# A change to a kernel

A Trainium2 kernel in raw Bass. Each change is traced through the code before it is run; then its result is given, and at the end why.

## The inputs

From the reference program:

~~~python
kernel_name = 'mk_prb_d1_jaxref_r4_e9b5a7'
_drawn_inputs = setup_inputs
def setup_inputs(seed: int=0):
    np.random.seed(seed)
    _w = jnp.asarray
    def _L0_attn_setup():
        import jax, jax.numpy as jnp
        import numpy as np
        D_MODEL = 256
        N_HEAD = 16
        SEQ = 512
        BATCH = 2
        key = jax.random.key(seed)
        x = jax.random.normal(key, (BATCH, SEQ, D_MODEL), dtype=jnp.float32)
        return {'x': x}
    _L0_attn_in = _L0_attn_setup()
    def _L0_ffn_setup():
        import jax, jax.numpy as jnp
        import numpy as np
        LORA_DIM = 16
        LORA_TOKEN_INDEX = 1
        B, S, D, H = (4, 512, 256, 1024)
        key = jax.random.key(seed)
        ks = jax.random.split(key, 6)
        x = jax.random.normal(ks[0], (B, S, D), dtype=jnp.float32)
        W1 = jax.random.normal(ks[1], (H, D), dtype=jnp.float32) * 0.02
        b1 = jnp.zeros((H,), dtype=jnp.float32)
        W2 = jax.random.normal(ks[2], (D, H), dtype=jnp.float32) * 0.02
        b2 = jnp.zeros((D,), dtype=jnp.float32)
        scale = jnp.asarray(0.001, dtype=jnp.float32)
        return {'x': x, 'W1': W1, 'b1': b1, 'W2': W2, 'b2': b2, 'scale': scale}
    _L0_ffn_in = _L0_ffn_setup()
    _d = {'L0_attn_x': _L0_attn_in['x'], 'L0_ffn_W1': _L0_ffn_in['W1'], 'L0_ffn_b1': _L0_ffn_in['b1'], 'L0_ffn_W2': _L0_ffn_in['W2'], 'L0_ffn_b2': _L0_ffn_in['b2'], 'L0_ffn_scale': _L0_ffn_in['scale']}
    _x0 = _d['L0_attn_x']
    _d['L0_attn_x'] = jax.random.normal(jax.random.fold_in(jax.random.key(seed), 1), (8, 1024, 256), dtype=_x0.dtype)
    del _x0
    return _d
def setup_inputs(seed=0):
    import zlib
    import numpy as np
    out = dict(_drawn_inputs(seed))
    spreads = {'L0_ffn_b1': (0.0, 0.313), 'L0_ffn_b2': (0.0, 0.1)}
    factors = {}
    for name, (base, spread) in spreads.items():
        noise = np.random.default_rng([zlib.crc32(name.encode()), seed]).standard_normal(out[name].shape)
        drawn = base * np.exp(spread * noise) if base else spread * noise
        out[name] = jnp.asarray(drawn.astype(out[name].dtype))
    for name, factor in factors.items():
        out[name] = (out[name] * factor).astype(out[name].dtype)
    return out
~~~

## The kernel

This version passes the check below. Parts that the changes do not touch are left out, as marked.

~~~python
from contextlib import ExitStack
import concourse.bass as bass
from concourse import mybir
FP32 = mybir.dt.float32
FP32R = mybir.dt.float32r
FP16 = mybir.dt.float16
I32 = mybir.dt.int32
ALU = mybir.AluOpType
ACT = mybir.ActivationFunctionType
B, S, D, HID = 8, 1024, 256, 1024
P = 128
HEADS, HD = 16, 16
NT = S // P
DT = D // P
MT = HID // P
BANK = 512
GH = 4
GROUPS = HEADS // GH
VW = 32
QSCALE = 1024.0
EXP_SCALE = HD ** -0.5 / QSCALE ** 2
EPS = 1e-5
CHUNK = 512
TB = CHUNK // P
NLORA = 4
HEAD_ROWS = 4 * HD
SLOTS = [
# ... lines 28 to 37 left out
NS = len(SLOTS)
HALF_DONE = (3, NS - 1)
SEQ = NS * GROUPS
ALL = B * SEQ
RING = 3
assert all(sum(n for _, _, n in segs) == BANK for segs in SLOTS)
assert sum(n for segs in SLOTS for _, _, n in segs) == sum(S - P * kb for kb in range(NT))
def columns(i):
    at = 0
    for kb, q0, n in SLOTS[i]:
        yield kb, q0, n, at, q0 == kb * P
        at += n
DIAG = [sum(c[4] for c in columns(i)) for i in range(NS)]
def masks_before(slot):
    return 2 * (slot // NS * sum(DIAG) + sum(DIAG[:slot % NS]))
PAIRS = SEQ // 2
BETWEEN = {
# ... lines 55 to 57 left out
BEHIND = {
# ... lines 59 to 71 left out
    13: [("ffn2", 1, 0, 18, 24)],
    14: [("ffn2", 1, 1, 0, 6)],
    15: [("ffn2", 1, 1, 6, 12)],
    16: [("ffn2", 1, 1, 12, 18)],
    17: [("ffn2", 1, 1, 18, 24)],
}
FIRST_BETWEEN = {**BETWEEN, 2: [], 3: [("ffn2", 0, 0, 0, 6)]}
FIRST_BEHIND = {
    **BEHIND,
    0: [],
    1: [],
    2: [("ffn1", 0, 0, MT)],
    3: [("ffn2", 0, 0, 6, 12)],
    4: [("ffn2", 0, 0, 12, 18)],
    5: [("ffn2", 0, 0, 18, 24)],
    6: [("ffn2", 0, 1, 0, 6)],
    7: [("ffn2", 0, 1, 6, 12)],
    8: [("ffn2", 0, 1, 12, 18)],
    9: [("ffn2", 0, 1, 18, 24)],
    10: [("ffn1", 1, 0, MT)],
}
def bursts(b):
    return (1, 10) if b else (2, 10)
FFN2_PASSES = 3 * MT
LN_STATS, LN_RSTD, LN_APPLY, TURN_XN, SPLIT_PAIR, ADD_B2 = 2, 3, (3, 4), (4, 6), (8, 9), (17, 17)
SCALE_ODD, ADD_M1, SPLIT_XT, SPLIT_M1, ADD_M2, COPY_V, SPLIT_M2 = 10, 10, 11, 13, 15, 16, (17, 0)
PIECES = 4
XT_USES = 4
EARLY = (4, 4)
GELUS = 4
def early_before(b, c):
    return sum(EARLY) * b + sum(EARLY[:c])
def between(b, p):
    return (BETWEEN if b else FIRST_BETWEEN).get(p, ())
def behind(b, p):
    return (BEHIND if b else FIRST_BEHIND).get(p, ())
def heads_of(g):
    return slice(2 * GH * (g // 2) + g % 2, 2 * GH * (g // 2 + 1), 2)
def _uses():
    pieces = [("xn", 0, u) for u in range(XT_USES)]
    for b in range(B):
        for p in range(PAIRS):
            for what, *key in (*between(b, p), *behind(b, p)):
                if what == "ffn1":
                    pieces += [(what, b, key[0], m) for m in range(*key[1:])]
                elif key[3] == FFN2_PASSES:
                    pieces.append((what, b, *key[:2]))
    bank, had, end = {}, [0, 0], {}
    for piece in pieces:
        at = piece[-1] % 2
        bank[piece] = at, had[at]
        had[at] += 1
        end[piece] = len(end)
    return {piece: (*bank[piece], end[piece]) for piece in bank}
USE = _uses()
assert len(USE) == XT_USES + B * (2 * MT + 2 * DT)
STACK_DMAS = 2 + GH
STORE_DMAS = 3
QUARTERS = P // VW
OUT_DMAS = QUARTERS * DT * 2
def attention_ffn(nc, x, w1t, w2t, b1, b2, scale, out):
    ctx = ExitStack()
    with ctx:
        def sb(name, shape, dt=FP32):
            return ctx.enter_context(nc.sbuf_tensor(name, shape, dt))
        def pb(name, shape):
            return ctx.enter_context(nc.psum_tensor(name, shape, FP32))
        def sem(name):
            return ctx.enter_context(nc.semaphore(name))
        k_dram = nc.dram_tensor("k_dram", [B, HEADS, HD, 2, S], FP16, kind="Internal").ap()
        q_dram = nc.dram_tensor("q_dram", [B, HEADS, HD, 2, 2, S], FP16, kind="Internal").ap()
        xt_dram = nc.dram_tensor("xt_dram", [B, 2, P, NT // 2, DT, QUARTERS, VW], FP32, kind="Internal").ap()
        even_dram = nc.dram_tensor("even_dram", [B, 2 * NLORA, D], FP32, kind="Internal").ap()
# ... lines 145 to 148 left out
        xn = sb("xn", [P, NT, D])
        xt_w2 = sb("xt_w2", [P, DT * S])
        xt = xt_w2[:, :].rearrange("p (t s) -> p t s", t=DT)
# ... lines 152 to 155 left out
        xt_pair = sb("xt_pair", [P, 2, DT, S], FP16)
# ... lines 157 to 164 left out
        even = sb("even", [P, 2 * NLORA, D])
# ... lines 166 to 174 left out
        ident = xn_turned[:, 0, 0, :, :].rearrange("p k r -> p (k r)")
# ... lines 176 to 178 left out
        scores = pb("scores", [P, 2, 2 * BANK])
        o_ps = pb("o_ps", [P, 2, BANK])
        work = pb("work", [P, 2, BANK])
        consts_in, b1_in = sem("consts_in"), sem("b1_in")
        ident_zero, ident_made, v_ones_made = sem("ident_zero"), sem("ident_made"), sem("v_ones_made")
        x_in = [sem(f"x_in{i}") for i in range(4)]
        acc_in, w1_in, w2_in = sem("acc_in"), sem("w1_in"), sem("w2_in")
        turned, turned_out, xt_in = sem("turned"), sem("turned_out"), sem("xt_in")
        stacks_in = [sem("stacks_in0"), sem("stacks_in1")]
        even_out, even_in, out_stored = sem("even_out"), sem("even_in"), sem("out_stored")
        xn_half_ready = sem("xn_half_ready")
        pair_out = [sem(f"pair_out{t}") for t in range(DT)]
        scores_ready, exp_done, masked, pv_done = sem("scores_ready"), sem("exp_done"), sem("masked"), sem("pv_done")
        o_evac = [sem("o_evac0"), sem("o_evac1")]
        work_ready = sem("work_ready")
        work_free = [sem("work_free0"), sem("work_free1")]
        g_split, m2_added, gelu_early = sem("g_split"), sem("m2_added"), sem("gelu_early")
        w1_ready, w2_ready = sem("w1_ready"), sem("w2_ready")
        xn_ready, pair_ready, xt_split, v_ready = sem("xn_ready"), sem("pair_ready"), sem("xt_split"), sem("v_ready")
        o_added, ffn_added, w2_half_free = sem("o_added"), sem("ffn_added"), sem("w2_half_free")
        chain = sem("chain")
        block = ctx.enter_context(nc.Block())
        def x_quarter(eng, b, i):
            blocks = slice(NT // 4 * i, NT // 4 * (i + 1))
            eng.dma_start(xn[:, blocks, :], x[b, :, :].rearrange("(t p) d -> p t d", p=P)[:, blocks, :])\
               .then_inc(x_in[i], 16)
        def acc_quarter(eng, b, j):
            eng.dma_start(acc[VW * j:VW * (j + 1), b % 2, :, :, :],
                          x[b, :, :].rearrange("(a r) (t j c) -> j r t a c", r=VW, t=DT, j=QUARTERS)[j]).then_inc(acc_in, 16)
        def q_part(eng, b, t, part):
            heads = slice(HEADS // DT * t, HEADS // DT * (t + 1))
            eng.dma_start(q_dram[b, heads, :, :, part, :].rearrange("h c a s -> (h c) a s"),
                          xt_pair[:, part, t, :].unsqueeze(1).broadcast_to([P, 2, S])).then_inc(pair_out[t], 16)
        def stacks_half(eng, b, g, h):
            rows = slice(HEAD_ROWS * h, HEAD_ROWS * (h + 1))
            eng.dma_start(q_stack[rows, g % 2, :, :],
                          q_dram[b, heads_of(g), :, :, :, :].rearrange("(u h) c a e s -> h (c a e) u s", h=2)[h])\
               .then_inc(stacks_in[g % 2], 16)
            for u in range(GH // 2):
                eng.dma_start(k_stack[rows, g % 2, u, :],
                              k_dram[b, heads_of(g), :, :, :].rearrange("(u h) c a s -> u h (c a) s", h=2)[u, h]
                              .unsqueeze(1).broadcast_to([2 * HD, 2, S])).then_inc(stacks_in[g % 2], 16)
        @block.sync
        def _(sp):
            def load_x(b):
                for i in range(4):
                    x_quarter(sp, b, i)
            def load_acc(b):
                for j in range(QUARTERS):
                    acc_quarter(sp, b, j)
            def store_acc(b, half, t):
                sp.wait_ge(o_added, 2 * (GROUPS * b + 2 * t + 1) + half + 1)
                sp.wait_ge(ffn_added, 2 * DT * b + DT * half + t + 1)
                rows = slice(BANK // VW * half, BANK // VW * (half + 1))
                for j in range(QUARTERS):
                    sp.dma_start(out[b, :, :].rearrange("(a r) (t j c) -> j r t a c", r=VW, t=DT, j=QUARTERS)[j, :, t, rows, :],
                                 acc[VW * j:VW * (j + 1), b % 2, t, rows, :]).then_inc(out_stored, 16)
            def load_w1():
                sp.dma_start(w1[:, :, :], w1t.rearrange("(t p) h -> p t h", p=P)).then_inc(w1_in, 16)
            def load_w2():
                sp.dma_start(w2, w2t.rearrange("(t p) o -> p t o", p=P)).then_inc(w2_in, 16)
            def store_even(b):
                sp.dma_start(even_dram[b, :, :], xn[1:1 + 4 * NLORA:2, 0, :]).then_inc(even_out, 16)
            def load_even(b):
                sp.wait_ge(even_out, 16 * b + 16)
                sp.dma_start(even[:, :, :], even_dram[b, :, :].partition_broadcast(P)).then_inc(even_in, 16)
            def store_k(b, t):
                heads = slice(HEADS // DT * t, HEADS // DT * (t + 1))
                sp.wait_ge(pair_ready, DT * b + t + 1)
                sp.dma_start(k_dram[b, heads, :, :, :].rearrange("h c a s -> (h c) a s"),
                             xt_pair[:, :, t, :]).then_inc(pair_out[t], 16)
            def store_heads(b, t):
                store_k(b, t)
                for part in range(2):
                    q_part(sp, b, t, part)
            def load_stacks(b, g):
                sp.wait_ge(pair_out[g // 2], 16 * STORE_DMAS * (b + 1))
                for h in range(2):
                    stacks_half(sp, b, g, h)
            def store_turned(b, half):
                sp.wait_ge(turned, 2 * (b - 1) + half + 1)
                sp.dma_start(xt_dram[b, half, :, :, :, :, :].rearrange("p n t k r -> p (n t k r)"),
                             xn_turned[:, :, :, :, :].rearrange("p n t k r -> p (n t k r)")).then_inc(turned_out, 16)
            def load_xt(b, half):
                sp.wait_ge(turned_out, 16 * (2 * (b - 1) + half + 1))
                for t in range(DT):
                    for k in range(QUARTERS):
                        sp.dma_start(xt[VW * k:VW * (k + 1), t, BANK * half:BANK * (half + 1)],
                                     xt_dram[b, half, :, :, t, k, :].rearrange("(i c) n r -> c n i r", i=QUARTERS))\
                          .then_inc(xt_in, 16)
            def scored(slots):
                sp.wait_ge(scores_ready, 2 * slots)
            x_quarter(sp, 0, 0)
            x_quarter(sp, 0, 2)
            load_w1()
            sp.wait_ge(xn_half_ready, 1)
            store_even(0)
            store_k(0, 0)
            q_part(sp, 0, 0, 0)
            sp.wait_ge(pair_out[0], 16 * STORE_DMAS)
            stacks_half(sp, 0, 0, 0)
            load_even(0)
            store_heads(0, 1)
            load_stacks(0, 1)
            sp.wait_ge(xt_split, 1)
            load_w2()
            for b in range(B):
                more = b + 1 < B
                if more:
                    sp.wait_ge(v_ready, GROUPS * (b + 1))
                    load_x(b + 1)
                    sp.wait_ge(w1_ready, b + 1)
                    load_w1()
                if b:
                    store_acc(b - 1, 1, 1)
                scored(SEQ * b + NS)
                load_stacks(b, 2)
                if more:
                    sp.wait_ge(xn_ready, b + 2)
                    store_even(b + 1)
                    store_turned(b + 1, 0)
                    sp.wait_ge(m2_added, b + 1)
                    load_even(b + 1)
                store_acc(b, 0, 0)
                if more:
# ... lines 304 to 309 left out
                if more:
                    store_heads(b + 1, 0)
                    store_heads(b + 1, 1)
                    sp.wait_ge(xt_split, b + 2)
                    load_w2()
                    scored(SEQ * b + 3 * NS)
                    load_stacks(b + 1, 0)
                    if b:
                        sp.wait_ge(out_stored, 16 * OUT_DMAS * b)
                    load_acc(b + 1)
                store_acc(b, 1, 0)
                store_acc(b, 0, 1)
                if more:
                    scored(SEQ * (b + 1))
                    load_stacks(b + 1, 1)
            store_acc(B - 1, 1, 1)
            sp.wait_ge(out_stored, 16 * OUT_DMAS * B)
        @block.gpsimd
        def _(pool):
            pool.memset(ident, 0.0).then_inc(ident_zero, 1)
            pool.memset(v_ones[:, :, :, HD:HD + 1], 1.0)
            pool.memset(v_ones[:, :, :, HD + 1:VW], 0.0).then_inc(v_ones_made, 1)
            pool.wait_ge(ident_zero, 1)
            pool.affine_select(out=ident, in_=ident, compare_op=ALU.not_equal, fill=1.0, base=0,
# ... lines 334 to 345 left out
        def _(act):
            def exps(slot):
                for half in range(2):
                    act.wait_ge(scores_ready, 2 * slot + half + 1)
                    act.activation(probs[:, slot % RING, 2 * half:2 * half + 2, :].rearrange("p h q -> p (h q)"),
                                   scores[:, half, :], ACT.Exp, scale=EXP_SCALE).then_inc(exp_done, 1)
            def copy_v(g):
                act.copy(v_ones[:, :, heads_of(g), 0:HD],
                         xn[:, :, :].rearrange("p t (h d) -> p t h d", h=HEADS)[:, :, heads_of(g), :]).then_inc(v_ready, 1)
            def gelus(b, c):
                for m in range(MT):
                    bank, had, end = USE["ffn1", b, c, m]
                    done = MT * (2 * b + c) + m
                    if m < EARLY[c]:
                        act.wait_ge(work_free[bank], had + 1)
                        act.activation(gelu[:, m % GELUS, :], gelu[:, m % GELUS, :], ACT.Gelu,
                                       bias=b1_sb[:, m:m + 1]).then_inc(gelu_early, 1)
                        continue
                    act.wait_ge(work_ready, end + 1)
                    act.wait_ge(g_split, done + 1 - GELUS)
                    act.activation(gelu[:, m % GELUS, :], work[:, bank, :], ACT.Gelu,
                                   bias=b1_sb[:, m:m + 1]).then_inc(work_free[bank], 1)
            x_quarter(act, 0, 1)
            x_quarter(act, 0, 3)
            act.dma_start(scale_sb[:, :], scale.partition_broadcast(P)).then_inc(consts_in, 16)
            act.dma_start(b1_sb[:, :], b1).then_inc(b1_in, 16)
            for j in range(QUARTERS):
                act.dma_start(b2_sb[VW * j:VW * (j + 1), :, :],
                              b2.rearrange("(t j c) -> j t c", t=DT, j=QUARTERS)[j].partition_broadcast(VW))\
                   .then_inc(consts_in, 16)
                acc_quarter(act, 0, j)
            act.wait_ge(xn_ready, 1)
            act.wait_ge(v_ones_made, 1)
            copy_v(0)
            act.wait_ge(pair_ready, 1)
            q_part(act, 0, 0, 1)
            copy_v(1)
            act.wait_ge(pair_out[0], 16 * STORE_DMAS)
            stacks_half(act, 0, 0, 1)
            copy_v(2)
            copy_v(3)
            exps(0)
            exps(1)
            act.wait_ge(b1_in, 16)
            for b in range(B):
                for p in range(PAIRS):
                    slot = SEQ * b + 2 * p
# ... lines 393 to 398 left out
        def _(pe):
            def bank_for(*piece):
                bank, had, _ = USE[piece]
                if had:
                    pe.wait_ge(work_free[bank], had)
                return bank
            def scores_of(slot):
                b, g, i = slot // SEQ, slot // NS % GROUPS, slot % NS
                if i == 0:
                    pe.wait_ge(stacks_in[g % 2], 16 * STACK_DMAS * (2 * b + g // 2 + 1))
                for half in range(2):
                    if 2 * slot + half >= 2:
                        pe.wait_ge(exp_done, 2 * slot + half - 1)
                    for kb, q0, n, at, _ in columns(i):
                        for h in range(2):
                            rows = slice(HEAD_ROWS * h, HEAD_ROWS * (h + 1))
                            last = pe.matmul(scores[:, half, h * BANK + at:h * BANK + at + n],
                                             k_stack[rows, g % 2, half, kb * P:(kb + 1) * P],
                                             q_stack[rows, g % 2, half, q0:q0 + n], start=at == 0, stop=True,
                                             skip_group_check=True)
                    last.then_inc(scores_ready, 1)
            def times_v(slot):
                b, g, i = slot // SEQ, slot // NS % GROUPS, slot % NS
                if i == 0:
                    pe.wait_ge(v_ready, GROUPS * b + g + 1)
                pe.wait_ge(exp_done, 2 * slot + 2)
                masks = masks_before(slot) + DIAG[i]
                for kb, q0, n, at, diagonal in columns(i):
                    half = q0 // BANK
                    if diagonal:
                        masks += 1
                        pe.wait_ge(masked, masks)
                    if kb == 0 and slot >= NS:
                        pe.wait_ge(o_evac[half], GROUPS * b + g)
                    for j in range(GH):
                        last = pe.matmul(o_ps[VW * j:VW * (j + 1), half, q0 % BANK:q0 % BANK + n],
                                         v_ones[:, kb, heads_of(g).start + 2 * j, :], probs[:, slot % RING, j, at:at + n],
                                         start=kb == 0, stop=True, skip_group_check=True)
                last.then_inc(pv_done, 1)
            def ffn1(b, c, first, until):
                tok = slice(CHUNK * c, CHUNK * (c + 1))
                if c == 0 and first == 0:
                    pe.wait_ge(w1_ready, b + 1)
                    pe.wait_ge(xt_split, b + 1)
                for m in range(first, until):
                    hid = slice(P * m, P * (m + 1))
                    bank = bank_for("ffn1", b, c, m)
                    passes = [(w, xx, t) for t in range(DT) for w, xx in ((w1_hi, xt_hi), (w1_hi, xt_lo), (w1_lo, xt_hi))]
                    for n, (w, xx, t) in enumerate(passes):
                        last = pe.matmul(work[:, bank, :], w[:, t, hid], xx[:, t, tok],
                                         start=n == 0, stop=n == len(passes) - 1)
                    last.then_inc(work_ready, 1)
            def ffn2(b, c, t, first, until):
                if first == 0 and t == 0:
                    pe.wait_ge(w2_ready, 2 * b + 1)
                bank = bank_for("ffn2", b, c, t) if first == 0 else USE["ffn2", b, c, t][0]
                cols = slice(P * t, P * (t + 1))
                passes = [(gg, w, m) for m in range(MT) for gg, w in ((g_hi, w2_hi), (g_lo, w2_hi), (g_hi, w2_lo))]
                for n in range(first, until):
                    gg, w, m = passes[n]
                    if t == 0 and n % 3 == 0:
                        pe.wait_ge(g_split, MT * (2 * b + c) + m + 1)
                    if t == 0 and n == FFN2_PASSES // 2:
                        pe.wait_ge(w2_ready, 2 * b + 2)
                    last = pe.matmul(work[:, bank, :], w[:, m, cols], gg[:, m, :],
                                     start=n == 0, stop=n == FFN2_PASSES - 1)
                    if (c, t, n) == (1, 1, FFN2_PASSES // 2 - 1):
                        last.then_inc(w2_half_free, 1)
                if until == FFN2_PASSES:
                    last.then_inc(work_ready, 1)
            def transpose_xn(u):
                if u == 0:
                    pe.wait_ge(xn_half_ready, 1)
                else:
                    pe.wait_ge(xn_ready, 1)
                bank = bank_for("xn", 0, u)
                for t in range(BANK // P):
                    last = pe.transpose(work[:, bank, P * t:P * (t + 1)],
                                        xn[:, 4 * (u % 2) + t, P * (u // 2):P * (u // 2 + 1)], ident)
                last.then_inc(work_ready, 1)
            pe.wait_ge(ident_made, 1)
            for u in range(XT_USES):
                transpose_xn(u)
            scores_of(0)
            scores_of(1)
            for b in range(B):
                for p in range(PAIRS):
                    slot = SEQ * b + 2 * p
                    if slot + 2 < ALL:
                        scores_of(slot + 2)
                    end = (b, p) == (B - 1, PAIRS - 1)
                    if not end:
                        times_v(slot)
                        times_v(slot + 1)
                    for what, *arg in between(b, p):
                        ffn2(b, *arg)
                    if slot + 3 < ALL:
                        scores_of(slot + 3)
# ... lines 497 to 505 left out
        def _(dve):
            links = [0]
            def link(ins):
                links[0] += 1
                ins.then_inc(chain, 1)
                dve.wait_ge(chain, links[0])
            def ln_stats(b):
                for t in range(NT):
                    if t % (NT // 4) == 0:
                        dve.wait_ge(x_in[t // (NT // 4)], 16 * b + 16)
                    ins = dve.bn_stats(stats[:, t, :], xn[:, t, :])
                link(ins)
                for t in range(NT):
                    ins = dve.bn_aggr(mean_var[:, t, :], stats[:, t, :])
                link(ins)
            def ln_rstd():
                link(dve.tensor_scalar(var_eps[:, :, :], mean_var[:, :, 1:2], EPS, None, ALU.add))
                link(dve.tensor_scalar(newton[:, :, :].bitcast(I32), var_eps[:, :, :].bitcast(I32), 1, None,
                                       ALU.logical_shift_right))
                link(dve.tensor_scalar(rstd[:, :, :].bitcast(I32), newton[:, :, :].bitcast(I32), -1.0,
                                       float(0x5F3759DF), ALU.mult, ALU.add))
                for _ in range(3):
                    link(dve.scalar_tensor_tensor(newton[:, :, :], rstd[:, :, :], -0.5, rstd[:, :, :], ALU.mult, ALU.mult))
                    link(dve.tensor_tensor(newton[:, :, :], newton[:, :, :], var_eps[:, :, :], ALU.mult))
                    link(dve.scalar_tensor_tensor(rstd[:, :, :], newton[:, :, :], 1.5, rstd[:, :, :], ALU.add, ALU.mult))
            def ln_apply(half, done):
                for t in range(NT // 2 * half, NT // 2 * (half + 1)):
                    ins = dve.tensor_scalar(xn[:, t, :], xn[:, t, :], mean_var[:, t, 0:1], rstd[:, t, :],
                                            ALU.subtract, ALU.mult)
                if done is not None:
                    ins.then_inc(done, 1)
            def evac_xt(b, u):
                bank, _, end = USE["xn", b, u]
                dve.wait_ge(work_ready, end + 1)
                dve.tensor_copy(xt[:, u // 2, BANK * (u % 2):BANK * (u % 2 + 1)], work[:, bank, :])\
                   .then_inc(work_free[bank], 1)
            def evacuated(*piece):
                bank, had, _ = USE[piece]
                dve.wait_ge(work_free[bank], had + 1)
            def turn_xn(half):
                for n in range(2):
                    blocks = slice(2 * n, 2 * n + 2)
                    ins = dve.transpose(xn_turned[:, blocks, :, :, :].rearrange("p n t k r -> p (n t k r)"),
                                        xn[:, NT // 2 * half + 2 * n:NT // 2 * half + 2 * n + 2, :]
                                        .rearrange("p n d -> p (n d)"))
                ins.then_inc(turned, 1)
            def split_pair(b, t):
                dve.wait_ge(xt_in, 32 * DT * QUARTERS * b)
                dve.wait_ge(pair_out[t], 16 * STORE_DMAS * b)
                link(dve.tensor_scalar(xt_pair[:, 0, t, :], xt[:, t, :], QSCALE, None, ALU.mult))
                dve.scalar_tensor_tensor(xt_pair[:, 1, t, :], xt[:, t, :], QSCALE, xt_pair[:, 0, t, :],
                                         ALU.mult, ALU.subtract).then_inc(pair_ready, 1)
            def split(hi, lo, full, done):
                link(dve.tensor_copy(hi, full))
                dve.tensor_tensor(lo, full, hi.bitcast(FP32), ALU.subtract).then_inc(done, 1)
            def scale_odd():
                rows = xt[:, :, 2:2 + 4 * NLORA:2]
                link(dve.tensor_scalar(odd[:, :, :], rows, scale_sb[:, 0:1], None, ALU.mult))
            def split_pieces(hi, lo, full, done, count=PIECES):
                n = hi.shape[1] // count
                pieces = [slice(n * i, n * (i + 1)) for i in range(count)]
                for cols in pieces:
                    ins = dve.tensor_copy(hi[:, cols], full[:, cols])
                link(ins)
                for cols in pieces:
                    ins = dve.tensor_tensor(lo[:, cols], full[:, cols], hi[:, cols].bitcast(FP32), ALU.subtract)
                ins.then_inc(done, 1)
            def split_xt():
                split_pieces(xt_hi[:, :, :].rearrange("p t s -> p (t s)"), xt_lo[:, :, :].rearrange("p t s -> p (t s)"),
                             xt_w2[:, :], xt_split)
            def copy_v(g):
                dve.tensor_copy(v_ones[:, :, heads_of(g), 0:HD],
                                xn[:, :, :].rearrange("p t (h d) -> p t h d", h=HEADS)[:, :, heads_of(g), :])\
                   .then_inc(v_ready, 1)
            def add_m1(b):
                dve.wait_ge(w1_in, 16 * b + 16)
                dve.wait_ge(even_in, 16 * b + 16)
                for t in range(DT):
                    for i in range(NLORA):
                        part = w1[:, t, D * i:D * (i + 1)]
                        ins = dve.scalar_tensor_tensor(part, even[:, i, :], odd[:, t, i:i + 1], part, ALU.mult, ALU.add)
                link(ins)
            def split_m1():
                split_pieces(w1_hi[:, :, :].rearrange("p t h -> p (t h)"), w1_lo[:, :, :].rearrange("p t h -> p (t h)"),
                             w1[:, :, :].rearrange("p t h -> p (t h)"), w1_ready)
            def add_m2(b):
                dve.wait_ge(w2_in, 16 * b + 16)
                step = HID // D
                cols = D // NLORA
                w2_v = w2.rearrange("p (c t) o -> p c t o", t=DT)
                for t in range(DT):
                    for i in range(NLORA):
                        part = w2_v[:, :, t, cols * i:cols * (i + 1)]
                        ins = dve.scalar_tensor_tensor(
                            part, even[:, NLORA + i, :].rearrange("p (a c) -> p c a", c=step),
                            odd[:, t, NLORA + i:NLORA + i + 1], part, ALU.mult, ALU.add)
                ins.then_inc(m2_added, 1)
                dve.wait_ge(m2_added, b + 1)
            def split_m2(half):
                rows = slice(MT // 2 * half, MT // 2 * (half + 1))
                split_pieces(w2_hi[:, rows, :].rearrange("p t o -> p (t o)"), w2_lo[:, rows, :].rearrange("p t o -> p (t o)"),
                             w2[:, rows, :].rearrange("p t o -> p (t o)"), w2_ready, PIECES // 2)
            def add_b2(b, t):
                dve.wait_ge(acc_in, 16 * QUARTERS * (b + 1))
                part = acc[:, b % 2, t, :, :]
                link(dve.tensor_tensor(part, part, b2_sb[:, t, :].unsqueeze(1).broadcast_to([P, S // VW, VW]), ALU.add))
            def evac_o(slot):
                b, g, half = slot // SEQ, slot // NS % GROUPS, HALF_DONE.index(slot % NS)
                dve.wait_ge(pv_done, slot + 1)
                dve.transpose(o_sb[:, :], o_ps[:, half, :]).then_inc(o_evac[half], 1)
                dve.wait_ge(o_evac[half], slot // NS + 1)
                o_t = o_sb[:, :].rearrange("p (a c) -> p a c", c=VW)
                link(dve.reciprocal(rden[:, :, :], o_t[:, :, HD:HD + 1]))
                link(dve.tensor_tensor(o_t[:, :, 0:HD], o_t[:, :, 0:HD],
                                       rden[:, :, :].broadcast_to([P, BANK // VW, HD]), ALU.mult))
                part = acc[:, b % 2, g // 2, BANK // VW * half:BANK // VW * (half + 1), HD * (g % 2):HD * (g % 2 + 1)]
                dve.tensor_tensor(part, part, o_t[:, :, 0:HD], ALU.add).then_inc(o_added, 1)
                dve.wait_ge(o_added, 2 * (slot // NS) + half + 1)
            def add_ffn(b, c, t):
                bank, _, end = USE["ffn2", b, c, t]
                dve.wait_ge(work_ready, end + 1)
                dve.transpose(o_sb[:, :], work[:, bank, :]).then_inc(work_free[bank], 1)
                evacuated("ffn2", b, c, t)
                part = acc[:, b % 2, t, CHUNK // VW * c:CHUNK // VW * (c + 1), :]
                dve.tensor_tensor(part, part, o_sb[:, :].rearrange("p (a c) -> p a c", c=VW), ALU.add)\
                   .then_inc(ffn_added, 1)
                dve.wait_ge(ffn_added, 2 * DT * b + DT * c + t + 1)
            def copy_early(b, c, first, until):
                for m in range(first, min(until, EARLY[c])):
                    bank, _, end = USE["ffn1", b, c, m]
                    dve.wait_ge(work_ready, end + 1)
                    dve.tensor_copy(gelu[:, m % GELUS, :], work[:, bank, :]).then_inc(work_free[bank], 1)
            def split_gelu(b, c):
                for m in range(MT):
                    if m < EARLY[c]:
                        dve.wait_ge(gelu_early, early_before(b, c) + m + 1)
                    else:
                        evacuated("ffn1", b, c, m)
                    split(g_hi[:, m, :], g_lo[:, m, :], gelu[:, m % GELUS, :], g_split)
            dve.wait_ge(v_ones_made, 1)
            ln_stats(0)
            ln_rstd()
            ln_apply(0, xn_half_ready)
            ln_apply(1, xn_ready)
            for t in range(DT):
                for half in range(2):
                    dve.wait_ge(work_ready, 2 * t + half + 1)
                    tok = slice(BANK * half, BANK * (half + 1))
                    link(dve.tensor_scalar(xt_pair[:, 0, t, tok], work[:, half, :], QSCALE, None, ALU.mult))
                    ins = dve.scalar_tensor_tensor(xt_pair[:, 1, t, tok], work[:, half, :], QSCALE,
                                                   xt_pair[:, 0, t, tok], ALU.mult, ALU.subtract)
                ins.then_inc(pair_ready, 1)
                for half in range(2):
                    evac_xt(0, 2 * t + half)
            dve.wait_ge(consts_in, 16 * (1 + QUARTERS))
            for u in range(XT_USES):
                evacuated("xn", 0, u)
            scale_odd()
            split_xt()
            add_m1(0)
            split_m1()
            for b in range(B):
                more = b + 1 < B
                for p in range(PAIRS):
                    slot = SEQ * b + 2 * p
                    end = (b, p) == (B - 1, PAIRS - 1)
                    def evac_slots():
                        for s in (slot, slot + 1):
                            if s % NS in HALF_DONE:
                                evac_o(s)
                    if p == SPLIT_M2[0] and more:
                        dve.wait_ge(w2_half_free, b + 1)
                        split_m2(0)
                    if b == 0 and p == 0:
                        add_m2(0)
                    if b == 0 and p == 1:
                        for t in range(DT):
                            add_b2(0, t)
                    if p not in bursts(b) and not end:
                        evac_slots()
                    if p == SPLIT_M2[1] and b or (b, p) == (0, 1):
                        split_m2(1 if b else 0)
                    for what, *arg in behind(b, p):
                        if what == "ffn1":
                            copy_early(b, *arg)
                            if arg[2] == MT:
                                split_gelu(b, arg[0])
                        elif arg[3] == FFN2_PASSES:
# ... lines 694 to 698 left out
                    if more:
# ... lines 700 to 705 left out
                        if p == LN_APPLY[1]:
                            ln_apply(1, xn_ready)
                            dve.wait_ge(xn_ready, b + 2)
                        for half in range(2):
                            if p == TURN_XN[half]:
                                if b or half:
                                    dve.wait_ge(turned_out, 16 * (2 * b + half))
                                turn_xn(half)
                        if p in SPLIT_PAIR:
                            split_pair(b + 1, SPLIT_PAIR.index(p))
                        for t in range(DT):
                            if p == ADD_B2[t]:
                                add_b2(b + 1, t)
                        if p == SCALE_ODD:
                            scale_odd()
                        if p == SPLIT_XT:
# ... lines 722 to 733 left out
def kernel(**inputs):
# ... lines 735 to 746 left out
    args = [nc.dram_tensor(n, a.shape, mybir.dt.from_np(a.dtype), kind="ExternalInput").ap() for n, a in arrays.items()]
    args.append(nc.dram_tensor("out", (B, S, D), FP32, kind="ExternalOutput").ap())
# ... lines 749 to 752 left out
~~~

## The check

Each version is built for the chip and then run in the instruction-level simulator with its race detector on. The run must end, and the outputs must be finite and agree with the reference within bounds. A version can fail by a data race, a semaphore race, a deadlock, NaN or inf, wrong values, a read of memory that it has not written, or a refusal by the build. The simulator fills memory that was never written with NaN and refuses most reads of bytes that still belong to an earlier tile. The race detector takes semaphore waits and drains, with what follows from them, as order. Queue order serves between TensorE's matmuls and transposes, except in the row-tile case below; on another engine it does not order a compute instruction's write after an earlier compute instruction's read, whatever the distance. It also counts as data races, when nothing orders them, two engines on one PSUM bank and 32-partition quadrant, reads included; two matmuls from different row tiles of one tiling mode into one bank and quadrant; and two Pool instructions in which different Q7 cores both read or both write the same 16 partitions, the cores being counted from each operand's start partition. A wait on an engine's compute instruction covers its earlier compute instructions. Most reads of SBUF or PSUM bytes last written under another tensor's name are refused, padding included.

## Change 1, to the kernel above

~~~diff
--- before.py
+++ after.py
@@ -75,25 +75,23 @@
     16: [("ffn2", 1, 1, 12, 18)],
     17: [("ffn2", 1, 1, 18, 24)],
 }
-FIRST_BETWEEN = {**BETWEEN, 2: [], 3: [("ffn2", 0, 0, 0, 6)]}
+FIRST_BETWEEN = {**BETWEEN, 1: [("ffn2", 0, 0, 0, 6)], 2: []}
 FIRST_BEHIND = {
     **BEHIND,
-    0: [],
-    1: [],
-    2: [("ffn1", 0, 0, MT)],
-    3: [("ffn2", 0, 0, 6, 12)],
-    4: [("ffn2", 0, 0, 12, 18)],
-    5: [("ffn2", 0, 0, 18, 24)],
-    6: [("ffn2", 0, 1, 0, 6)],
-    7: [("ffn2", 0, 1, 6, 12)],
-    8: [("ffn2", 0, 1, 12, 18)],
-    9: [("ffn2", 0, 1, 18, 24)],
-    10: [("ffn1", 1, 0, MT)],
+    0: [("ffn1", 0, 0, MT)],
+    1: [("ffn2", 0, 0, 6, 12)],
+    2: [("ffn2", 0, 0, 12, 18)],
+    3: [("ffn2", 0, 0, 18, 24)],
+    4: [("ffn2", 0, 1, 0, 5)],
+    5: [("ffn2", 0, 1, 5, 10)],
+    6: [("ffn2", 0, 1, 10, 15)],
+    7: [("ffn2", 0, 1, 15, 20)],
+    8: [("ffn2", 0, 1, 20, 24)],
 }
 def bursts(b):
-    return (1, 10) if b else (2, 10)
+    return (1, 10) if b else (0, 10)
 FFN2_PASSES = 3 * MT
-LN_STATS, LN_RSTD, LN_APPLY, TURN_XN, SPLIT_PAIR, ADD_B2 = 2, 3, (3, 4), (4, 6), (8, 9), (17, 17)
+LN_STATS, LN_RSTD, LN_APPLY, TURN_XN, SPLIT_PAIR, ADD_B2 = 2, 3, (3, 4), (4, 6), (10, 10), (8, 9)
 SCALE_ODD, ADD_M1, SPLIT_XT, SPLIT_M1, ADD_M2, COPY_V, SPLIT_M2 = 10, 10, 11, 13, 15, 16, (17, 0)
 PIECES = 4
 XT_USES = 4
@@ -108,7 +106,7 @@
 def heads_of(g):
     return slice(2 * GH * (g // 2) + g % 2, 2 * GH * (g // 2 + 1), 2)
 def _uses():
-    pieces = [("xn", 0, u) for u in range(XT_USES)]
+    pieces = []
     for b in range(B):
         for p in range(PAIRS):
             for what, *key in (*between(b, p), *behind(b, p)):
@@ -124,7 +122,7 @@
         end[piece] = len(end)
     return {piece: (*bank[piece], end[piece]) for piece in bank}
 USE = _uses()
-assert len(USE) == XT_USES + B * (2 * MT + 2 * DT)
+assert len(USE) == B * (2 * MT + 2 * DT)
 STACK_DMAS = 2 + GH
 STORE_DMAS = 3
 QUARTERS = P // VW
@@ -182,11 +180,14 @@
         consts_in, b1_in = sem("consts_in"), sem("b1_in")
         ident_zero, ident_made, v_ones_made = sem("ident_zero"), sem("ident_made"), sem("v_ones_made")
         x_in = [sem(f"x_in{i}") for i in range(4)]
-        acc_in, w1_in, w2_in = sem("acc_in"), sem("w1_in"), sem("w2_in")
+        acc_in = [sem("acc_in0"), sem("acc_in1")]
+        w1_in, w2_in = sem("w1_in"), sem("w2_in")
         turned, turned_out, xt_in = sem("turned"), sem("turned_out"), sem("xt_in")
         stacks_in = [sem("stacks_in0"), sem("stacks_in1")]
         even_out, even_in, out_stored = sem("even_out"), sem("even_in"), sem("out_stored")
         xn_half_ready = sem("xn_half_ready")
+        first_t, first_hi, first_lo, first_xt = sem("first_t"), sem("first_hi"), sem("first_lo"), sem("first_xt")
+        first_rows, first_even = sem("first_rows"), sem("first_even")
         pair_out = [sem(f"pair_out{t}") for t in range(DT)]
         scores_ready, exp_done, masked, pv_done = sem("scores_ready"), sem("exp_done"), sem("masked"), sem("pv_done")
         o_evac = [sem("o_evac0"), sem("o_evac1")]
@@ -198,13 +199,14 @@
         o_added, ffn_added, w2_half_free = sem("o_added"), sem("ffn_added"), sem("w2_half_free")
         chain = sem("chain")
         block = ctx.enter_context(nc.Block())
+        first_bank = [work[:, 0, :], work[:, 1, :], o_ps[:, 0, :], o_ps[:, 1, :]]
         def x_quarter(eng, b, i):
             blocks = slice(NT // 4 * i, NT // 4 * (i + 1))
             eng.dma_start(xn[:, blocks, :], x[b, :, :].rearrange("(t p) d -> p t d", p=P)[:, blocks, :])\
                .then_inc(x_in[i], 16)
         def acc_quarter(eng, b, j):
             eng.dma_start(acc[VW * j:VW * (j + 1), b % 2, :, :, :],
-                          x[b, :, :].rearrange("(a r) (t j c) -> j r t a c", r=VW, t=DT, j=QUARTERS)[j]).then_inc(acc_in, 16)
+                          x[b, :, :].rearrange("(a r) (t j c) -> j r t a c", r=VW, t=DT, j=QUARTERS)[j]).then_inc(acc_in[b % 2], 16)
         def q_part(eng, b, t, part):
             heads = slice(HEADS // DT * t, HEADS // DT * (t + 1))
             eng.dma_start(q_dram[b, heads, :, :, part, :].rearrange("h c a s -> (h c) a s"),
@@ -240,7 +242,7 @@
             def store_even(b):
                 sp.dma_start(even_dram[b, :, :], xn[1:1 + 4 * NLORA:2, 0, :]).then_inc(even_out, 16)
             def load_even(b):
-                sp.wait_ge(even_out, 16 * b + 16)
+                sp.wait_ge(even_out, 16 * b)
                 sp.dma_start(even[:, :, :], even_dram[b, :, :].partition_broadcast(P)).then_inc(even_in, 16)
             def store_k(b, t):
                 heads = slice(HEADS // DT * t, HEADS // DT * (t + 1))
@@ -271,17 +273,15 @@
             x_quarter(sp, 0, 0)
             x_quarter(sp, 0, 2)
             load_w1()
-            sp.wait_ge(xn_half_ready, 1)
-            store_even(0)
             store_k(0, 0)
             q_part(sp, 0, 0, 0)
             sp.wait_ge(pair_out[0], 16 * STORE_DMAS)
             stacks_half(sp, 0, 0, 0)
-            load_even(0)
+            sp.wait_ge(xt_split, 1)
+            load_w2()
             store_heads(0, 1)
             load_stacks(0, 1)
-            sp.wait_ge(xt_split, 1)
-            load_w2()
+            load_acc(0)
             for b in range(B):
                 more = b + 1 < B
                 if more:
@@ -294,6 +294,9 @@
                 scored(SEQ * b + NS)
                 load_stacks(b, 2)
                 if more:
+                    if b:
+                        sp.wait_ge(out_stored, 16 * OUT_DMAS * b)
+                    load_acc(b + 1)
                     sp.wait_ge(xn_ready, b + 2)
                     store_even(b + 1)
                     store_turned(b + 1, 0)
@@ -314,9 +317,6 @@
                     load_w2()
                     scored(SEQ * b + 3 * NS)
                     load_stacks(b + 1, 0)
-                    if b:
-                        sp.wait_ge(out_stored, 16 * OUT_DMAS * b)
-                    load_acc(b + 1)
                 store_acc(b, 1, 0)
                 store_acc(b, 0, 1)
                 if more:
@@ -352,6 +352,10 @@
             def copy_v(g):
                 act.copy(v_ones[:, :, heads_of(g), 0:HD],
                          xn[:, :, :].rearrange("p t (h d) -> p t h d", h=HEADS)[:, :, heads_of(g), :]).then_inc(v_ready, 1)
+            def copy_even(half):
+                act.wait_ge(first_rows, half + 1)
+                act.copy(even[:, NLORA * half:NLORA * (half + 1), :].rearrange("p i d -> p (i d)"), scores[:, half, :])\
+                   .then_inc(first_even, 1)
             def gelus(b, c):
                 for m in range(MT):
                     bank, had, end = USE["ffn1", b, c, m]
@@ -373,17 +377,22 @@
                 act.dma_start(b2_sb[VW * j:VW * (j + 1), :, :],
                               b2.rearrange("(t j c) -> j t c", t=DT, j=QUARTERS)[j].partition_broadcast(VW))\
                    .then_inc(consts_in, 16)
-                acc_quarter(act, 0, j)
-            act.wait_ge(xn_ready, 1)
-            act.wait_ge(v_ones_made, 1)
-            copy_v(0)
+            for u in range(XT_USES):
+                act.wait_ge(first_t, u + 1)
+                act.activation(xt_pair[:, 0, u // 2, BANK * (u % 2):BANK * (u % 2 + 1)], first_bank[u], ACT.Copy,
+                               scale=QSCALE).then_inc(first_hi, 1)
             act.wait_ge(pair_ready, 1)
             q_part(act, 0, 0, 1)
-            copy_v(1)
+            for u in range(XT_USES):
+                act.wait_ge(first_lo, u + 1)
+                act.copy(xt[:, u // 2, BANK * (u % 2):BANK * (u % 2 + 1)], first_bank[u]).then_inc(first_xt, 1)
+            copy_even(0)
             act.wait_ge(pair_out[0], 16 * STORE_DMAS)
             stacks_half(act, 0, 0, 1)
-            copy_v(2)
-            copy_v(3)
+            copy_even(1)
+            act.wait_ge(v_ones_made, 1)
+            for g in range(GROUPS):
+                copy_v(g)
             exps(0)
             exps(1)
             act.wait_ge(b1_in, 16)
@@ -466,19 +475,21 @@
                         last.then_inc(w2_half_free, 1)
                 if until == FFN2_PASSES:
                     last.then_inc(work_ready, 1)
-            def transpose_xn(u):
-                if u == 0:
-                    pe.wait_ge(xn_half_ready, 1)
-                else:
-                    pe.wait_ge(xn_ready, 1)
-                bank = bank_for("xn", 0, u)
-                for t in range(BANK // P):
-                    last = pe.transpose(work[:, bank, P * t:P * (t + 1)],
-                                        xn[:, 4 * (u % 2) + t, P * (u // 2):P * (u // 2 + 1)], ident)
-                last.then_inc(work_ready, 1)
             pe.wait_ge(ident_made, 1)
             for u in range(XT_USES):
-                transpose_xn(u)
+                pe.wait_ge(xn_half_ready if u == 0 else xn_ready, 1)
+                for t in range(BANK // P):
+                    last = pe.transpose(first_bank[u][:, P * t:P * (t + 1)],
+                                        xn[:, 4 * (u % 2) + t, P * (u // 2):P * (u // 2 + 1)], ident)
+                last.then_inc(first_t, 1)
+            for i in range(2 * NLORA):
+                row = 2 * i + 1
+                last = pe.matmul(scores[:, i // NLORA, D * (i % NLORA):D * (i % NLORA + 1)],
+                                 ident[:, row:row + 1].broadcast_to([P, P]), xn[:, 0, :], start=i % 2 == 0, stop=True,
+                                 skip_group_check=True)
+                if i % NLORA == NLORA - 1:
+                    last.then_inc(first_rows, 1)
+            pe.wait_ge(first_even, 2)
             scores_of(0)
             scores_of(1)
             for b in range(B):
@@ -487,6 +498,8 @@
                     if slot + 2 < ALL:
                         scores_of(slot + 2)
                     end = (b, p) == (B - 1, PAIRS - 1)
+                    if slot == 0:
+                        pe.wait_ge(first_xt, XT_USES)
                     if not end:
                         times_v(slot)
                         times_v(slot + 1)
@@ -534,11 +547,6 @@
                                             ALU.subtract, ALU.mult)
                 if done is not None:
                     ins.then_inc(done, 1)
-            def evac_xt(b, u):
-                bank, _, end = USE["xn", b, u]
-                dve.wait_ge(work_ready, end + 1)
-                dve.tensor_copy(xt[:, u // 2, BANK * (u % 2):BANK * (u % 2 + 1)], work[:, bank, :])\
-                   .then_inc(work_free[bank], 1)
             def evacuated(*piece):
                 bank, had, _ = USE[piece]
                 dve.wait_ge(work_free[bank], had + 1)
@@ -579,7 +587,10 @@
                    .then_inc(v_ready, 1)
             def add_m1(b):
                 dve.wait_ge(w1_in, 16 * b + 16)
-                dve.wait_ge(even_in, 16 * b + 16)
+                if b:
+                    dve.wait_ge(even_in, 16 * b)
+                else:
+                    dve.wait_ge(first_even, 1)
                 for t in range(DT):
                     for i in range(NLORA):
                         part = w1[:, t, D * i:D * (i + 1)]
@@ -590,6 +601,8 @@
                              w1[:, :, :].rearrange("p t h -> p (t h)"), w1_ready)
             def add_m2(b):
                 dve.wait_ge(w2_in, 16 * b + 16)
+                if b == 0:
+                    dve.wait_ge(first_even, 2)
                 step = HID // D
                 cols = D // NLORA
                 w2_v = w2.rearrange("p (c t) o -> p c t o", t=DT)
@@ -606,7 +619,7 @@
                 split_pieces(w2_hi[:, rows, :].rearrange("p t o -> p (t o)"), w2_lo[:, rows, :].rearrange("p t o -> p (t o)"),
                              w2[:, rows, :].rearrange("p t o -> p (t o)"), w2_ready, PIECES // 2)
             def add_b2(b, t):
-                dve.wait_ge(acc_in, 16 * QUARTERS * (b + 1))
+                dve.wait_ge(acc_in[b % 2], 16 * QUARTERS * (b // 2 + 1))
                 part = acc[:, b % 2, t, :, :]
                 link(dve.tensor_tensor(part, part, b2_sb[:, t, :].unsqueeze(1).broadcast_to([P, S // VW, VW]), ALU.add))
             def evac_o(slot):
@@ -647,19 +660,17 @@
             ln_rstd()
             ln_apply(0, xn_half_ready)
             ln_apply(1, xn_ready)
-            for t in range(DT):
-                for half in range(2):
-                    dve.wait_ge(work_ready, 2 * t + half + 1)
-                    tok = slice(BANK * half, BANK * (half + 1))
-                    link(dve.tensor_scalar(xt_pair[:, 0, t, tok], work[:, half, :], QSCALE, None, ALU.mult))
-                    ins = dve.scalar_tensor_tensor(xt_pair[:, 1, t, tok], work[:, half, :], QSCALE,
-                                                   xt_pair[:, 0, t, tok], ALU.mult, ALU.subtract)
-                ins.then_inc(pair_ready, 1)
-                for half in range(2):
-                    evac_xt(0, 2 * t + half)
+            for u in range(XT_USES):
+                tok = slice(BANK * (u % 2), BANK * (u % 2 + 1))
+                dve.wait_ge(first_hi, u + 1)
+                ins = dve.scalar_tensor_tensor(xt_pair[:, 1, u // 2, tok], first_bank[u], QSCALE,
+                                               xt_pair[:, 0, u // 2, tok], ALU.mult, ALU.subtract)
+                ins.then_inc(first_lo, 1)
+                if u % 2:
+                    dve.wait_ge(first_lo, u + 1)
+                    dve.sem_inc(pair_ready, 1)
             dve.wait_ge(consts_in, 16 * (1 + QUARTERS))
-            for u in range(XT_USES):
-                evacuated("xn", 0, u)
+            dve.wait_ge(first_xt, XT_USES)
             scale_odd()
             split_xt()
             add_m1(0)
@@ -678,13 +689,14 @@
                         split_m2(0)
                     if b == 0 and p == 0:
                         add_m2(0)
+                        split_m2(0)
                     if b == 0 and p == 1:
                         for t in range(DT):
                             add_b2(0, t)
                     if p not in bursts(b) and not end:
                         evac_slots()
-                    if p == SPLIT_M2[1] and b or (b, p) == (0, 1):
-                        split_m2(1 if b else 0)
+                    if p == SPLIT_M2[1] and b:
+                        split_m2(1)
                     for what, *arg in behind(b, p):
                         if what == "ffn1":
                             copy_early(b, *arg)
@@ -711,8 +723,9 @@
                                 if b or half:
                                     dve.wait_ge(turned_out, 16 * (2 * b + half))
                                 turn_xn(half)
-                        if p in SPLIT_PAIR:
-                            split_pair(b + 1, SPLIT_PAIR.index(p))
+                        for t in range(DT):
+                            if p == SPLIT_PAIR[t]:
+                                split_pair(b + 1, t)
                         for t in range(DT):
                             if p == ADD_B2[t]:
                                 add_b2(b + 1, t)
~~~

### Trace

1. Hunks in order.
- Schedule tables: batch 0 ffn1(0,0) moves to p=0 and ffn2(0,0) to p=1..3. ffn2(0,1) runs p=4..8 in fives. The override of `BEHIND[10]` goes. bursts(0)=(0,10), SPLIT_PAIR=(10,10), ADD_B2=(8,9).
- `_uses`: the "xn" pieces leave, so `work` counts restart at 0.
- Semaphores: acc_in becomes two; first_t, first_hi, first_lo, first_xt, first_rows and first_even are new. `first_bank` is work 0, work 1, o_ps 0, o_ps 1.
- SP: store_even(0)/load_even(0) go, even_out counts drop by 16, load_w2 moves up, load_acc(0) is new, and load_acc(b+1) moves earlier.
- ACT: hi conversion, xt copies, copy_even, copy_v placed later, acc loads gone.
- PE: transposes into four banks, eight row matmuls into `scores`, waits on first_even and first_xt.
- DVE: lo part only, `sem_inc(pair_ready)`, new waits in add_m1/add_m2/add_b2, split_m2(0) at p=0.

2. Sizes: SLOTS cover 1024+896+...+128=4608 columns, so NS=9, SEQ=36, PAIRS=18, HALF_DONE=(3,8). ffn2(0,0) ranges are 0-6, 6-12, 12-18, 18-24; ffn2(0,1) are 0-5, 5-10, 10-15, 15-20, 20-24. Both chains are complete. ffn1(1) in batch 0 now comes from the left-out BEHIND entries 9 to 12. The printed assert requires 20 pieces per batch, and the 13..17 entries begin with ffn2(1,0) 18-24, so ffn1(1) lies in 9..12 or thereabouts. Batch 0 has finished ffn2(0,1) at p=8.

3. Transposes. u=0 waits xn_half_ready and reads blocks 0..3; u=1..3 wait xn_ready. Destinations are four different banks. ACT waits `first_t` u+1 and reads bank u while PE writes a later bank. DVE waits `first_hi` u+1 before reading that bank, and ACT's second read waits `first_lo` u+1. At u=0, for example, ACT hi, DVE lo, ACT xt are a chain; when ACT copies bank 0, DVE may be on bank 1. No bank is shared by two engines at once.

4. Are hi and lo right? hi = fp16(1024·x), lo = 1024·x − hi, column range BANK*(u%2), t=u//2, matching the transpose of `xn[:, 4*(u%2)+t, P*(u//2)...]`. The DVE instruction has one PSUM input and one SBUF input, which is allowed. ACT may read PSUM and write fp16 to SBUF.

5. pair_ready by `dve.sem_inc`: could it fire before the data lands? A sequencer increment alone is no completion signal, as the Trainium skill's PSUM page warns about a trailing nop. Here `dve.wait_ge(first_lo, u + 1)` stands before it, and that increment sits on the lo instruction. At u=1 pair_ready becomes 1, at u=3 it becomes 2. ACT's hi writes are ordered too, through first_hi.

6. Row matmuls: stationary `ident[:, row:row+1]` broadcast to 128 columns, so out[m,n]=xn[row,0,n]. Rows are 1,3,...,15, the same as the removed `xn[1:1 + 4 * NLORA:2, 0, :]`. i=0 writes columns 0-255 of a bank with start; i=1 writes 256-511 without. The skill's PSUM page says a start clears the bits of the whole bank, so i=1 finds its bits clear and overwrites. i=2 starts the next bank, i=3 follows; half 1 is alike. All four quadrants are covered each time. The zeros in ident multiply finite numbers. K, M and N are 128, 128, 256, legal.

7. copy_even(half) waits first_rows half+1 (increments at i=3 and i=7), reading half 0 while PE may write half 1, other banks. PE waits first_even 2 before scores_of(0). DVE add_m1 needs even 0..3 and waits 1; add_m2 needs 4..7 and waits 2. `even` is written by ACT under its own name before either read.

8. Later loads of even: load_even(1) waits even_out 16, which store_even(1) alone supplies, and comes after m2_added 1. add_m1(1) waits even_in 16. The shift by one holds for b=7: seven loads, 112.

9. Reuse of the borrowed banks. o_ps is first written by times_v(0), behind `pe.wait_ge(first_xt, XT_USES)`; DVE's last read is ordered through first_lo into ACT. `work` is first written by ffn1 after xt_split 1, which DVE signals after waiting first_xt 4. m=0 and m=1 have had=0 and need no more. m=2 waits work_free[0] 1, from copy_early's increment; counts agree with USE.

10. ident lies in xn_turned. turn_xn(0) at p=4 has no wait of its own. DVE waited first_even 2 at p=0, and ACT had waited first_rows 2, after all PE reads of ident. Closed. xn itself: load_x(1) waits v_ready 4, given by ACT's copies, after ACT waited first_t 4 and first_rows 2. ACT's copies of xn follow xn_ready through PE.

11. xt_w2: ACT writes xt; DVE scale_odd is linked, then split_xt signals xt_split; SP waits that before load_w2. Start-up cycle? SP waits pair_out[0] 48, needing store_k, SP's q_part and ACT's q_part, which needs pair_ready 1. ACT's copies need first_lo; DVE needs first_hi and first_xt. PE waits first_even 2, which follows ACT's pair_out wait, and nothing there needs PE beyond its transposes and row matmuls. No cycle.

12. acc. load_acc(0) issues before the batch loop, and add_b2(0) at p=1 waits acc_in[0] 64, before evac of slot 3. load_acc(1) increments acc_in[1], so it cannot satisfy that wait. load_acc(b+1) for b≥1 waits out_stored 256·b, and store_acc(b-1,1,1) has just been issued, while no store of batch b has. So exactly the earlier 16·b DMAs count. Parity (b+1)%2 is that of b-1, fully stored. For b=2, acc_in[0] must reach 128; that increment comes after SP waited on o_added past the first wait.

13. add_b2(b+1) at p=8, 9: is its load surely issued? SP needs scored(36b+9), issued by PE by p=4, and earlier-batch work. In batch 0 p=8 it needs v_ready 4 and w1_ready 1, both already given. No cycle.

14. split_pair both at p=10, before scale_odd in that iteration; waits are unchanged and later than before. SP then waits pair_ready and xt_split b+2 (p=11), with no DVE wait on a later SP action in between; add_m1's even_in was loaded earlier. The load_xt calls are in left-out lines.

15. w2 split: add_m2(0) waits m2_added, then split_m2(0) at p=0 gives w2_ready 1, which between(0,1) waits. g_split comes from p=0. Pass 12 at PE behind(0,2) waits w2_ready 2, from split_m2(1) of batch 0. That call is in left-out lines. The old schedule needed it by behind(0,4); if it sat at p=3 after add_ffn(0,0,0), DVE would wait for PE and PE for DVE. The printed lines do not show its place; nothing shown puts it that late.

16. Evacuations with bursts(0)=(0,10): at p=0 slots 0 and 1 are not in HALF_DONE. Slot 3 at p=1 waits pv_done 4, and PE reaches times_v(3) before its ffn2 there. Slot 8 at p=4 follows add_ffn at p=3, which PE passes first. Even if times_v(10) and later wait for it, there is no cycle.

17. Weighing: no printed fault found. The riskiest new access is PE's reuse of o_ps after ACT and DVE read it, closed by `pe.wait_ge(first_xt, XT_USES)`. The remaining doubt is the unseen place of split_m2(1), which would show as a deadlock. The forecast is a pass.

Verdict before the run: it passes the check (chance of passing: 83 in 100).

### Result

The version passed the check. It also gave the right result on a Trainium2 chip.

## Why change 1 passed

A near version failed with a semaphore race:

~~~text
SemaphoreRace: SP (I-94) increments semaphore 109:acc_in from 64 to 80 and is not ordered after DVE (I-9599)'s wait for it >= 64, which can be met by SP (I-75) (incremented it to 16), SP (I-76) (incremented it to 32), SP (I-77) (incremented it to 48), SP (I-78) (incremented it to 64) and also by SP (I-76) (incremented it to 32), SP (I-77) (incremented it to 48), SP (I-78) (incremented it to 64) and this update: on hardware the wait may pass after either.
~~~

From that version to this one:

~~~diff
--- before.py
+++ after.py
@@ -181,5 +181,6 @@
         ident_zero, ident_made, v_ones_made = sem("ident_zero"), sem("ident_made"), sem("v_ones_made")
         x_in = [sem(f"x_in{i}") for i in range(4)]
-        acc_in, w1_in, w2_in = sem("acc_in"), sem("w1_in"), sem("w2_in")
+        acc_in = [sem("acc_in0"), sem("acc_in1")]
+        w1_in, w2_in = sem("w1_in"), sem("w2_in")
         turned, turned_out, xt_in = sem("turned"), sem("turned_out"), sem("xt_in")
         stacks_in = [sem("stacks_in0"), sem("stacks_in1")]
@@ -206,5 +207,5 @@
         def acc_quarter(eng, b, j):
             eng.dma_start(acc[VW * j:VW * (j + 1), b % 2, :, :, :],
-                          x[b, :, :].rearrange("(a r) (t j c) -> j r t a c", r=VW, t=DT, j=QUARTERS)[j]).then_inc(acc_in, 16)
+                          x[b, :, :].rearrange("(a r) (t j c) -> j r t a c", r=VW, t=DT, j=QUARTERS)[j]).then_inc(acc_in[b % 2], 16)
         def q_part(eng, b, t, part):
             heads = slice(HEADS // DT * t, HEADS // DT * (t + 1))
@@ -619,5 +620,5 @@
                              w2[:, rows, :].rearrange("p t o -> p (t o)"), w2_ready, PIECES // 2)
             def add_b2(b, t):
-                dve.wait_ge(acc_in, 16 * QUARTERS * (b + 1))
+                dve.wait_ge(acc_in[b % 2], 16 * QUARTERS * (b // 2 + 1))
                 part = acc[:, b % 2, t, :, :]
                 link(dve.tensor_tensor(part, part, b2_sb[:, t, :].unsqueeze(1).broadcast_to([P, S // VW, VW]), ALU.add))
~~~

The weak place is acc: `load_acc(0)` now goes out on SP before the batch loop, and `load_acc(b + 1)` moves up behind `scored(SEQ * b + NS)`.

In the near version both used one `acc_in`. `add_b2(0)` waited for 64, yet SP (I-94) could raise the count from 64 to 80 unordered with that wait. The message lists a set that meets 64 without I-75: a quarter of acc not landed could pass. The skill's DMA page gives the rule: completion is not FIFO, so a later DMA in flight on the same semaphore can fill a count meant for an earlier one.

Here `acc_in[b % 2]` sends batch 1 to `acc_in[1]`. Batch 2 is next on `acc_in[0]`, and SP issues it only after `out_stored` reaches 16·16·1 = 256, that is, after all batch 0 stores, which follow `add_b2(0)`. The wait `16 * QUARTERS * (b // 2 + 1)` then asks 64, 64, 128, 128 and so on. The same `out_stored` wait protects reuse of the acc half.

In the kernel before the change one semaphore was enough: `load_acc(1)` stood behind `sp.wait_ge(xt_split, b + 2)`, and DVE signals that at p=11, after `add_b2(0)` at p=1.

The trace in hindsight. Step 12 decided it: "load_acc(1) increments acc_in[1], so it cannot satisfy that wait", with the `out_stored` count of 256·b recounted correctly.

Step 3 is false at "when ACT copies bank 0, DVE may be on bank 1": before its first xt copy ACT waits for `pair_ready` 1, which DVE gives only after `first_lo` 2, so DVE is past bank 1 by then. Its conclusion that no bank is shared stands.

Step 16's "times_v(10) and later wait for it" cannot be settled from the printed lines. The condition is `kb == 0 and slot >= NS` with NS=9, so slot 9 can wait too, but whether it waits for `o_evac[0]` (slot 3) or `o_evac[1]` (slot 8) depends on SLOTS, which is left out. Either way the wait at p=4 comes after slot 8's `pv_done`, so no cycle follows.

Step 15 rested on the unseen place of `split_m2(1)`, and step 2 on left-out BEHIND entries. The pass settles the doubt about a deadlock there, on the simulator and on the chip run.

To carry over. When a DMA load is moved earlier, check whether its increments can reach a wait meant for the previous load on the same semaphore; if nothing orders them after that wait or after the increments it counts, the wait is a race, and separate semaphores for the two loads cure it, as here.
